# Layer-norm statistics in the load phase, constant fills of the key stacks, and a two-bank pipelined gating front in the FFN with normalisation split between VectorE and GpSimd

A Trainium2 kernel in raw Bass, reviewed for correctness before it was run.

## The reference

~~~python
import numpy as np
import jax
import jax.numpy as jnp
def _softmax(x, axis=-1):
    return jax.nn.softmax(x, axis=axis)
def _gelu(x):
    return jax.nn.gelu(x, approximate=True)
def _silu(x):
    return jax.nn.silu(x)
def _sigmoid(x):
    return jax.nn.sigmoid(x)
def _layernorm(x, axis=-1, eps=1e-05):
    m = jnp.mean(x, axis=axis, keepdims=True)
    v = jnp.var(x, axis=axis, keepdims=True)
    return (x - m) / jnp.sqrt(v + eps)
def _scatter_add(tgt, idx, src, axis=0):
    return tgt.at[idx].add(src)
def _segment_sum(src, seg, n):
    return jax.ops.segment_sum(src, seg, n)
kernel_name = 'mk_hybrid_d1_jaxref_r8_291142'
def setup_inputs(seed: int=0):
    np.random.seed(seed)
    _w = jnp.asarray
    def _L0_attn_a_setup():
        import jax, jax.numpy as jnp
        import numpy as np
        N_EMBD = 128
        N_HEADS = 16
        HEAD_DIM = N_EMBD // N_HEADS
        NUM_BUCKETS = 32
        MAX_DISTANCE = 64
        def _relative_position_bucket(relative_position):
            rp = jnp.maximum(-relative_position, 0)
            max_exact = NUM_BUCKETS // 2
            is_small = rp < max_exact
            rp_f = jnp.maximum(rp, 1).astype(jnp.float32)
            large = max_exact + (jnp.log(rp_f / max_exact) / np.log(MAX_DISTANCE / max_exact) * (NUM_BUCKETS - max_exact)).astype(jnp.int32)
            large = jnp.minimum(large, NUM_BUCKETS - 1)
            return jnp.where(is_small, rp, large)
        key = jax.random.key(seed)
        ks = jax.random.split(key, 10)
        B, S = (2, 256)
        std = 1.0 / np.sqrt(N_EMBD)
        inp = {'hidden_states': jax.random.normal(ks[0], (B, S, N_EMBD), dtype=jnp.float32), 'Wq': jax.random.normal(ks[1], (N_EMBD, N_EMBD), dtype=jnp.float32) * std, 'bq': jnp.zeros((N_EMBD,), jnp.float32), 'Wk': jax.random.normal(ks[2], (N_EMBD, N_EMBD), dtype=jnp.float32) * std, 'bk': jnp.zeros((N_EMBD,), jnp.float32), 'Wv': jax.random.normal(ks[3], (N_EMBD, N_EMBD), dtype=jnp.float32) * std, 'bv': jnp.zeros((N_EMBD,), jnp.float32), 'Wo': jax.random.normal(ks[4], (N_EMBD, N_EMBD), dtype=jnp.float32) * std, 'bo': jnp.zeros((N_EMBD,), jnp.float32), 'rel_bias': jax.random.normal(ks[5], (NUM_BUCKETS, N_HEADS), dtype=jnp.float32) * 0.1}
        return inp
    _L0_attn_a_in = _L0_attn_a_setup()
    def _L0_attn_b_setup():
        import jax, jax.numpy as jnp
        import numpy as np
        B, S, E, H = (4, 256, 128, 16)
        HD = E // H
        key = jax.random.key(seed)
        ks = jax.random.split(key, 5)
        scale = 1.0 / np.sqrt(E)
        x = jax.random.normal(ks[0], (B, S, E), dtype=jnp.float32)
        Wqkv = jax.random.uniform(ks[1], (E, 3 * E), dtype=jnp.float32, minval=-scale, maxval=scale)
        bqkv = jax.random.uniform(ks[2], (3 * E,), dtype=jnp.float32, minval=-scale, maxval=scale)
        Wout = jax.random.uniform(ks[3], (E, E), dtype=jnp.float32, minval=-scale, maxval=scale)
        bout = jax.random.uniform(ks[4], (E,), dtype=jnp.float32, minval=-scale, maxval=scale)
        return {'x': x, 'Wqkv': Wqkv, 'bqkv': bqkv, 'Wout': Wout, 'bout': bout}
    _L0_attn_b_in = _L0_attn_b_setup()
    def _L0_ffn_setup():
        import jax, jax.numpy as jnp
        import numpy as np
        TEMPERATURE = 1.0
        TOPK = 2
        key = jax.random.key(seed)
        ks = jax.random.split(key, 6)
        S, B, H, F, E = (256, 4, 128, 512, 8)
        x = jax.random.normal(ks[0], (S, B, H), dtype=jnp.float32)
        gate_w = jax.random.normal(ks[1], (E, H), dtype=jnp.float32) * (1.0 / np.sqrt(H))
        w1 = jax.random.normal(ks[2], (E, H, F), dtype=jnp.float32) * (1.0 / np.sqrt(H))
        b1 = jnp.zeros((E, F), dtype=jnp.float32)
        w2 = jax.random.normal(ks[3], (E, F, H), dtype=jnp.float32) * (1.0 / np.sqrt(F))
        b2 = jnp.zeros((E, H), dtype=jnp.float32)
        return {'x': x, 'gate_w': gate_w, 'w1': w1, 'b1': b1, 'w2': w2, 'b2': b2}
    _L0_ffn_in = _L0_ffn_setup()
    _d = {'L0_attn_a_hidden_states': _L0_attn_a_in['hidden_states'], 'L0_attn_a_Wq': _L0_attn_a_in['Wq'], 'L0_attn_a_bq': _L0_attn_a_in['bq'], 'L0_attn_a_Wk': _L0_attn_a_in['Wk'], 'L0_attn_a_bk': _L0_attn_a_in['bk'], 'L0_attn_a_Wv': _L0_attn_a_in['Wv'], 'L0_attn_a_bv': _L0_attn_a_in['bv'], 'L0_attn_a_Wo': _L0_attn_a_in['Wo'], 'L0_attn_a_bo': _L0_attn_a_in['bo'], 'L0_attn_a_rel_bias': _L0_attn_a_in['rel_bias'], 'L0_attn_b_Wqkv': _L0_attn_b_in['Wqkv'], 'L0_attn_b_bqkv': _L0_attn_b_in['bqkv'], 'L0_attn_b_Wout': _L0_attn_b_in['Wout'], 'L0_attn_b_bout': _L0_attn_b_in['bout'], 'L0_ffn_gate_w': _L0_ffn_in['gate_w'], 'L0_ffn_w1': _L0_ffn_in['w1'], 'L0_ffn_b1': _L0_ffn_in['b1'], 'L0_ffn_w2': _L0_ffn_in['w2'], 'L0_ffn_b2': _L0_ffn_in['b2']}
    _x0 = _d['L0_attn_a_hidden_states']
    _d['L0_attn_a_hidden_states'] = jax.random.normal(jax.random.fold_in(jax.random.key(seed), 1), (16, 512, 128), dtype=_x0.dtype)
    del _x0
    return _d
def reference(L0_attn_a_hidden_states, L0_attn_a_Wq, L0_attn_a_bq, L0_attn_a_Wk, L0_attn_a_bk, L0_attn_a_Wv, L0_attn_a_bv, L0_attn_a_Wo, L0_attn_a_bo, L0_attn_a_rel_bias, L0_attn_b_Wqkv, L0_attn_b_bqkv, L0_attn_b_Wout, L0_attn_b_bout, L0_ffn_gate_w, L0_ffn_w1, L0_ffn_b1, L0_ffn_w2, L0_ffn_b2):
    def _L0_attn_a_ref(hidden_states, Wq, bq, Wk, bk, Wv, bv, Wo, bo, rel_bias):
        import jax, jax.numpy as jnp
        import numpy as np
        N_EMBD = 128
        N_HEADS = 16
        HEAD_DIM = N_EMBD // N_HEADS
        NUM_BUCKETS = 32
        MAX_DISTANCE = 64
        def _relative_position_bucket(relative_position):
            rp = jnp.maximum(-relative_position, 0)
            max_exact = NUM_BUCKETS // 2
            is_small = rp < max_exact
            rp_f = jnp.maximum(rp, 1).astype(jnp.float32)
            large = max_exact + (jnp.log(rp_f / max_exact) / np.log(MAX_DISTANCE / max_exact) * (NUM_BUCKETS - max_exact)).astype(jnp.int32)
            large = jnp.minimum(large, NUM_BUCKETS - 1)
            return jnp.where(is_small, rp, large)
        B, S, _ = hidden_states.shape
        def shape(x):
            return x.reshape(B, S, N_HEADS, HEAD_DIM).transpose(0, 2, 1, 3)
        scale = 1.0 / np.sqrt(HEAD_DIM)
        q = shape(hidden_states @ Wq + bq)
        k = shape(hidden_states @ Wk + bk)
        v = shape(hidden_states @ Wv + bv)
        scores = jnp.einsum('bhqd,bhkd->bhqk', q * scale, k)
        ctx = jnp.arange(S)[:, None]
        mem = jnp.arange(S)[None, :]
        bucket = _relative_position_bucket(mem - ctx)
        position_bias = rel_bias[bucket].transpose(2, 0, 1)[None]
        scores = scores + position_bias * 8.0
        attn = jax.nn.softmax(scores.astype(jnp.float32), axis=-1).astype(scores.dtype)
        ctx_out = jnp.einsum('bhqk,bhkd->bhqd', attn, v)
        ctx_out = ctx_out.transpose(0, 2, 1, 3).reshape(B, S, N_EMBD)
        return ctx_out @ Wo + bo
    def _L0_attn_b_ref(x, Wqkv, bqkv, Wout, bout):
        import jax, jax.numpy as jnp
        import numpy as np
        B, S, E, H = (4, 256, 128, 16)
        HD = E // H
        b, s, e = x.shape
        qkv = x @ Wqkv + bqkv
        qkv = qkv.reshape(b, s, H, 3 * HD)
        q, k, v = (qkv[..., :HD], qkv[..., HD:2 * HD], qkv[..., 2 * HD:])
        scores = jnp.einsum('bqhd,bkhd->bhqk', q, k) / jnp.sqrt(jnp.float32(HD))
        attn = jax.nn.softmax(scores, axis=-1)
        out = jnp.einsum('bhqk,bkhd->bqhd', attn, v).reshape(b, s, e)
        return out @ Wout + bout
    def _L0_ffn_ref(x, gate_w, w1, b1, w2, b2):
        import jax, jax.numpy as jnp
        import numpy as np
        TEMPERATURE = 1.0
        TOPK = 2
        s, b, h = x.shape
        x_flat = x.reshape(s * b, h)
        logits = x_flat @ gate_w.T
        probs = jax.nn.softmax(logits / TEMPERATURE, axis=-1)
        topk_probs, topk_idx = jax.lax.top_k(probs, TOPK)
        hidden = jax.nn.relu(jnp.einsum('th,ehf->tef', x_flat, w1) + b1[None])
        all_out = jnp.einsum('tef,efh->teh', hidden, w2) + b2[None]
        gathered = jnp.take_along_axis(all_out, topk_idx[:, :, None], axis=1)
        y_flat = jnp.sum(gathered * topk_probs[:, :, None], axis=1)
        return y_flat.reshape(s, b, h)
    x = L0_attn_a_hidden_states
    x = x + _L0_attn_a_ref(_layernorm(x, axis=-1), L0_attn_a_Wq, L0_attn_a_bq, L0_attn_a_Wk, L0_attn_a_bk, L0_attn_a_Wv, L0_attn_a_bv, L0_attn_a_Wo, L0_attn_a_bo, L0_attn_a_rel_bias)
    x = x + _L0_ffn_ref(_layernorm(x, axis=-1), L0_ffn_gate_w, L0_ffn_w1, L0_ffn_b1, L0_ffn_w2, L0_ffn_b2)
    x = x + _L0_attn_b_ref(_layernorm(x, axis=-1), L0_attn_b_Wqkv, L0_attn_b_bqkv, L0_attn_b_Wout, L0_attn_b_bout)
    x = x + _L0_ffn_ref(_layernorm(x, axis=-1), L0_ffn_gate_w, L0_ffn_w1, L0_ffn_b1, L0_ffn_w2, L0_ffn_b2)
    return x
_drawn_inputs = setup_inputs
def setup_inputs(seed=0):
    import zlib
    import numpy as np
    out = dict(_drawn_inputs(seed))
    spreads = {'L0_attn_a_bq': (0.0, 0.1),
     'L0_attn_a_bk': (0.0, 0.1),
     'L0_attn_a_bv': (0.0, 0.1),
     'L0_attn_a_bo': (0.0, 0.1),
     'L0_ffn_b1': (0.0, 0.1),
     'L0_ffn_b2': (0.0, 0.1)}
    factors = {}
    for name, (base, spread) in spreads.items():
        noise = np.random.default_rng([zlib.crc32(name.encode()), seed]).standard_normal(out[name].shape)
        drawn = base * np.exp(spread * noise) if base else spread * noise
        out[name] = jnp.asarray(drawn.astype(out[name].dtype))
    for name, factor in factors.items():
        out[name] = (out[name] * factor).astype(out[name].dtype)
    return out
~~~

## The kernel before

This version passed the check below.

Parts that the change does not touch are left out, as marked.

~~~python
import concourse.bass as bass
from concourse import mybir
from contextlib import ExitStack
import numpy as np
F32 = mybir.dt.float32
BF16 = mybir.dt.bfloat16
I32 = mybir.dt.int32
ALU = mybir.AluOpType
ACT = mybir.ActivationFunctionType
AX = mybir.AxisListType
BATCH, SEQ, EMBD = 16, 512, 128
P = 128
TILES = SEQ // P
HEADS, HEAD_DIM = 16, 8
GROUPS, GROUP = 4, 4
EXPERTS, FFN_DIM = 8, 512
FFN_CHUNKS = FFN_DIM // P
BUCKETS, MAX_DISTANCE = 32, 64
LN_EPS = 1e-5
PARTS = 3
PROD_ROWS = PARTS * PARTS * HEAD_DIM
CONST_ROW = PROD_ROWS
MAX_ROW = 96
A_ROWS = MAX_ROW
B_ROWS = MAX_ROW + PARTS
BAND = P + MAX_DISTANCE
CHUNK_TILES = 16
CHUNKS = BATCH * TILES // CHUNK_TILES
SLOT_TILES = (2 * CHUNK_TILES * P - EXPERTS) // P + EXPERTS
RING = 4
AHEAD = 5
LOADS = 4
V_COLS = HEAD_DIM + 1
class Step:
    def __init__(self, first, stride=0, reg=None):
        self.first, self.stride, self.reg = first, stride, reg
    def at(self, count):
        base = count(self.first)
        if self.reg is None:
            return base
        rate = count(self.first + self.stride) - base
        return base + rate * self.reg
def wait(eng, sem, value):
    if isinstance(value, int) and value <= 0:
        return
    eng.wait_ge(sem, value)
class Sems:
    def __init__(self, nc):
        self.nc, self.held = nc, []
    def new(self, name):
        self.held.append(self.nc.alloc_semaphore(name))
        return self.held[-1]
    def clear(self):
        self.nc.clear_and_free_semaphores(self.held)
        self.nc.all_engine_barrier()
        self.held = []
def wait_apart(eng, sem, value, passed):
    eng.wait_ge(sem, value)
    eng.sem_inc(passed, 1)
def bias_buckets(limit):
# ... lines 61 to 65 left out
    return np.where(d < exact, d, np.minimum(large, BUCKETS - 1))
def tokens(x, first):
    if isinstance(first, int):
        return x[:, first:first + TILES]
    return x[:, bass.ds(first, TILES)]
def words(stack):
    return stack.rearrange("p h q -> p (h q)").bitcast(F32)
def load_phase(nc, sems, x_dram, x_sb, mv_all, ident, sorted_dram):
    with ExitStack() as ctx:
        stats = ctx.enter_context(nc.sbuf_tensor("ld_stats", [P, TILES, 6], F32))
        mv = ctx.enter_context(nc.sbuf_tensor("ld_mv", [P, TILES, 2], F32))
        x_loaded = [sems.new(f"ld_x_loaded{i}") for i in range(LOADS)]
        stats_done = sems.new("ld_stats_done")
        mv_done = sems.new("ld_mv_done")
        mv_kept = sems.new("ld_mv_kept")
        passed = sems.new("ld_passed")
        zeros = ctx.enter_context(nc.sbuf_tensor("ld_zeros", [P, SLOT_TILES, EMBD], F32))
        zeroed = sems.new("ld_zeroed")
        zeros_stored = sems.new("ld_zeros_stored")
        ident_done = sems.new("ld_ident_done")
        x_tiles = x_dram.rearrange("b (t p) e -> p (b t) e", p=P)
        with nc.Block() as block:
            @block.sync
            def _(sp):
                n = BATCH * TILES // LOADS
# ... lines 91 to 97 left out
            @block.gpsimd
            def _(pool):
                nc.gpsimd.memset(zeros[:], 0.0).then_inc(zeroed, 1)
                nc.gpsimd.memset(ident[:], 0.0).then_inc(zeroed, 1)
                pool.wait_ge(zeroed, 2)
                nc.gpsimd.affine_select(out=ident[:], in_=ident[:], compare_op=ALU.not_equal, fill=1.0, base=0,
                                        pattern=[[-1, P]], channel_multiplier=1).then_inc(ident_done, 1)
                pool.wait_ge(ident_done, 1)
            @block.vector
            def _(dve):
                for i in range(LOADS):
                    dve.wait_ge(x_loaded[i], 16)
                    with dve.Fori(i * BATCH // LOADS, (i + 1) * BATCH // LOADS) as b:
                        x_b = tokens(x_sb, b * TILES)
                        for t in range(TILES):
                            nc.vector.bn_stats(stats[:, t, :], x_b[:, t, :]).then_inc(stats_done, 1)
                        wait_apart(dve, stats_done, (b + 1) * TILES, passed)
                        for t in range(TILES):
                            nc.vector.bn_aggr(mv[:, t, :], stats[:, t, :]).then_inc(mv_done, 1)
                        wait_apart(dve, mv_done, (b + 1) * TILES, passed)
                        nc.vector.tensor_copy(tokens(mv_all, b * TILES), mv[:]).then_inc(mv_kept, 1)
                        dve.wait_ge(mv_kept, b + 1)
class Norm:
    def __init__(self, nc, sems, ctx, tag, mv_all, rstd):
        self.nc, self.mv_all, self.rstd = nc, mv_all, rstd
        self.var = ctx.enter_context(nc.sbuf_tensor(tag + "_var", [P, BATCH * TILES], F32))
        self.root = ctx.enter_context(nc.sbuf_tensor(tag + "_root", [P, BATCH * TILES], F32))
        self.var_ready = sems.new(tag + "_var_ready")
        self.root_ready = sems.new(tag + "_root_ready")
        self.chain = sems.new(tag + "_rstd_chain")
    def on_scalar(self, act):
        act.wait_ge(self.var_ready, 1)
        self.nc.scalar.activation(self.root[:], self.var[:], ACT.Sqrt).then_inc(self.root_ready, 1)
    def on_vector(self, dve):
        nc, var, root, rstd = self.nc, self.var, self.root, self.rstd
        nc.vector.tensor_scalar(var[:], self.mv_all[:, :, 1], LN_EPS, None, ALU.add).then_inc(self.var_ready, 1)
        dve.wait_ge(self.root_ready, 1)
        nc.vector.reciprocal(rstd[:], root[:]).then_inc(self.chain, 1)
        dve.wait_ge(self.chain, 1)
        nc.vector.tensor_tensor(root[:], rstd[:], rstd[:], ALU.mult).then_inc(self.chain, 1)
        dve.wait_ge(self.chain, 2)
        nc.vector.tensor_tensor(root[:], root[:], var[:], ALU.mult).then_inc(self.chain, 1)
        dve.wait_ge(self.chain, 3)
        nc.vector.tensor_scalar(root[:], root[:], -0.5, 1.5, ALU.mult, ALU.add).then_inc(self.chain, 1)
        dve.wait_ge(self.chain, 4)
        nc.vector.tensor_tensor(rstd[:], rstd[:], root[:], ALU.mult).then_inc(self.chain, 1)
        dve.wait_ge(self.chain, 5)
STAGE_LAG = {"front": 2, "A": 1, "B": 0, "tail": -1}
SLOTS = HEADS
SPARE_USES = [
# ... lines 148 to 151 left out
SCALAR_SIDE = [
# ... lines 153 to 155 left out
VECTOR_SIDE = [
# ... lines 157 to 163 left out
REST_SLOTS = {5: 0, 7: 1}
LAST_PART_SLOTS = {6: 0, 8: 1}
# ... lines 166 to 177 left out
def attention_phase(nc, sems, tag, x_sb, mv_all, rstd, ident, w_dram, rel_bias):
    scale = float(1.0 / np.sqrt(HEAD_DIM))
    biased = rel_bias is not None
    with ExitStack() as ctx:
        def sb(name, shape, dt=F32):
            return ctx.enter_context(nc.sbuf_tensor(tag + name, shape, dt))
# ... lines 184 to 210 left out
        a_ps = ctx.enter_context(nc.psum_tensor(tag + "a_ps", [P, TILES, SEQ], F32))
        b_ps = ctx.enter_context(nc.psum_tensor(tag + "b_ps", [P, 2, SEQ], F32))
        o_ps = ctx.enter_context(nc.psum_tensor(tag + "o_ps", [P, SEQ], F32))
        spare = ctx.enter_context(nc.psum_tensor(tag + "spare", [P, SEQ], F32))
        parts_dram = [nc.dram_tensor(f"{tag}parts_{n}", (EMBD, PARTS, SEQ), BF16, kind="Internal").ap() for n in "qk"]
# ... lines 216 to 219 left out
        with nc.Block() as block:
# ... lines 221 to 232 left out
                sp.dma_start(bv_dst, w_dram["bv"]).then_inc(weights_loaded, 16)
                sp.dma_start(bo_rows[:], w_dram["bo"]).then_inc(weights_loaded, 16)
                sp.wait_ge(weights_loaded, 16 * 8)
            @block.gpsimd
            def _(pool):
                if not biased:
                    for i in range(2):
                        nc.gpsimd.memset(words(k_stack[i][64:MAX_ROW]), 0.0).then_inc(filled, 1)
                        pool.wait_ge(filled, i + 1)
            @block.scalar
            def _(act):
                norm.on_scalar(act)
            @block.vector
            def _(dve):
                norm.on_vector(dve)
                if not biased:
                    for i in range(2):
                        nc.vector.memset(words(q_stack[i][64:MAX_ROW]), 0.0)
                nc.vector.memset(o_ps[:], 0.0)
                nc.vector.memset(v_stage[:, :, :, HEAD_DIM:V_COLS], 1.0)
                for i in range(2):
                    nc.vector.memset(k_stack[i][MAX_ROW:B_ROWS], 1.0)
                dve.wait_ge(weights_loaded, 16 * 8)
                nc.vector.tensor_scalar(qk_bias[:, 0:1], qk_bias[:, 0:1], scale, None, ALU.mult)
        x_normed = sem("x_normed")
        spare_full = sem("spare_full")
        spare_free = sem("spare_free")
        high_ready = sem("high_ready")
        rest_ready = sem("rest_ready")
        mid_ready = sem("mid_ready")
        parts_ready = sem("parts_ready")
# ... lines 264 to 284 left out
        PAIRS = HEADS * TILES // 2
# ... lines 286 to 293 left out
        with nc.Block() as block:
            @block.sync
            def _(sp):
                def load_stacks(which, h):
                    for i in range(PARTS):
# ... lines 299 to 302 left out
                        q_rows = parts_dram[0].rearrange("(h d) j n -> d j h n", d=HEAD_DIM)
                        sp.dma_start(k_stack[which][rows, heads, :], k_rows[:, heads, :]).then_inc(stack_loaded[h], 16)
                        for j in range(PARTS):
                            dst = q_stack[which][row + j:row + j + PARTS * (HEAD_DIM - 1) + 1:PARTS, heads, :]
# ... lines 307 to 312 left out
                def step(st, par, on):
                    if on("A"):
                        wait(sp, b_full, st.at(lambda s: HEADS * TILES * s))
                        load_stacks(1 - par, 1)
                    if on("B"):
                        store_max(par, 1, st.at(lambda s: 6 * s + 6))
                    if on("A"):
                        wait_apart(sp, stack_loaded[1], st.at(lambda s: 16 * per_half * (s + 2)), passed)
                    if on("front"):
                        for i in range(2):
                            sp.wait_ge(parts_ready, st.at(lambda s: 2 * (s + 2) + i + 1))
                            sp.dma_start(parts_dram[i], parts[i][:]).then_inc(parts_stored, 16)
                        wait_apart(sp, parts_stored, st.at(lambda s: 32 * (s + 3)), passed)
                        wait(sp, b_full, st.at(lambda s: HEADS * TILES * s + half * TILES))
                        load_stacks(par, 0)
                    if on("A"):
                        store_max(1 - par, 0, st.at(lambda s: 6 * (s + 1) + 3))
                    if on("front"):
                        wait_apart(sp, stack_loaded[0], st.at(lambda s: 16 * per_half * (s + 3)), passed)
                steps(sp, step)
                for h in range(2):
                    sp.wait_ge(stack_loaded[h], 16 * per_half * BATCH)
                    sp.wait_ge(max_stored[h], 16 * PARTS * BATCH)
            @block.tensor
            def _(pe):
                def use_spare(st, what):
                    wait(pe, spare_free, st.at(lambda s: spare_index(what)(s) - 1))
                def transposes(out, src, rows):
                    for t in range(TILES):
                        last = nc.tensor.transpose(out[0:rows, t * P:(t + 1) * P], src(t), ident[:])
                    return last
                def spare_use(st, what, par):
# ... lines 345 to 353 left out
                    elif what == "xT":
                        pe.wait_ge(x_normed, st.at(lambda s: s + 3))
                        use_spare(st, what)
                        last = transposes(spare, lambda t: x_norm[:, t, :], P)
# ... lines 358 to 381 left out
                def value_products(st, par, on, slot):
# ... lines 383 to 386 left out
                    if c == 0:
# ... lines 388 to 391 left out
                        pe.wait_ge(v_ready, st.at(lambda s: s - lag + 1))
                        wait(pe, heads_kept, st.at(lambda s: GROUPS * (s - lag) + g))
                    for j in range(GROUP):
                        h = GROUP * g + j
# ... lines 396 to 399 left out
                def step(st, par, on):
                    for slot in range(SLOTS):
# ... lines 402 to 405 left out
                        for c in range(TILES):
                            if on("A"):
                                if c % 2 == 0:
                                    wait(pe, max_taken, st.at(lambda s: PAIRS * (s + 1) + 2 * slot + c // 2 - 1))
                                last = nc.tensor.matmul(a_ps[:, c, :],
                                                        q_stack[1 - par][0:A_ROWS, slot, c * P:(c + 1) * P],
# ... lines 412 to 414 left out
                            if on("B"):
                                wait(pe, exp_done, st.at(lambda s: HEADS * TILES * s + TILES * slot + c - 1))
                                nc.tensor.matmul(b_ps[:, c % 2, :],
                                                 k_stack[par][0:B_ROWS, slot, c * P:(c + 1) * P],
# ... lines 419 to 620 left out
def setup_bias(nc, sems, tag, probs, work_a, work_b, q_stack, k_stack, band, rel_bias, spare):
# ... lines 622 to 625 left out
    with ExitStack() as ctx:
        def sb(name, shape, dt=F32):
            return ctx.enter_context(nc.sbuf_tensor(tag + name, shape, dt))
# ... lines 629 to 641 left out
        factors_dram = nc.dram_tensor(tag + "factors_dram", (HEADS, deltas), F32, kind="Internal").ap()
        const_dram = nc.dram_tensor(tag + "const_dram", (HEADS, PARTS * TILES, SEQ), BF16, kind="Internal").ap()
# ... lines 644 to 659 left out
        with nc.Block() as block:
            @block.sync
            def _(sp):
# ... lines 663 to 677 left out
                for which in range(2):
                    sp.dma_start(q_stack[which][CONST_ROW:CONST_ROW + PARTS * TILES, :, :],
                                 const_dram.rearrange("h r q -> r h q")).then_inc(rows_loaded, 16)
                    for i in range(PARTS):
                        row = CONST_ROW + i * TILES
                        sp.dma_start(k_stack[which][row:row + TILES, :, :], tile_is).then_inc(rows_loaded, 16)
                sp.wait_ge(rows_loaded, 16 * 2 * (1 + PARTS))
            @block.gpsimd
            def _(pool):
                for i in range(2):
                    nc.gpsimd.memset(words(k_stack[i][64:MAX_ROW]), 0.0).then_inc(stacks_filled, 1)
                    pool.wait_ge(stacks_filled, i + 1)
                nc.gpsimd.memset(flip, 0.0).then_inc(flip_steps, 1)
                pool.wait_ge(flip_steps, 1)
                nc.gpsimd.affine_select(out=flip, in_=flip, compare_op=ALU.not_equal, fill=1.0, base=-(P - 1),
                                        pattern=[[1, P]], channel_multiplier=1).then_inc(flip_steps, 1)
                pool.wait_ge(flip_steps, 2)
                nc.gpsimd.memset(tile_is, 1.0).then_inc(flip_steps, 1)
                pool.wait_ge(flip_steps, 3)
                nc.gpsimd.affine_select(out=tile_is, in_=tile_is, compare_op=ALU.is_ge, fill=0.0, base=0,
                                        pattern=[[0, HEADS], [1, SEQ]], channel_multiplier=-P).then_inc(tiles_marked, 1)
                pool.wait_ge(tiles_marked, 1)
                nc.gpsimd.affine_select(out=tile_is, in_=tile_is, compare_op=ALU.is_ge, fill=0.0, base=P - 1,
                                        pattern=[[0, HEADS], [-1, SEQ]], channel_multiplier=P).then_inc(tiles_marked, 1)
            @block.scalar
            def _(act):
                act.wait_ge(run_ready, 1)
                nc.scalar.activation(factors, factors, ACT.Exp).then_inc(factors_ready, 1)
            @block.tensor
            def _(pe):
                pe.wait_ge(flip_steps, 2)
                pe.wait_ge(flipped_loaded, 16)
                for n in range(HEADS * BAND // SEQ):
                    if n:
                        pe.wait_ge(band_kept, n)
                    nc.tensor.matmul(spare[:], flip, flipped[:, n * SEQ:(n + 1) * SEQ],
                                     start=True, stop=True).then_inc(band_full, 1)
            @block.vector
            def _(dve):
                links = [0]
                def link(instruction):
                    links[0] += 1
                    instruction.then_inc(chain, 1)
                    dve.wait_ge(chain, links[0])
                dve.wait_ge(bias_loaded, 16)
                link(nc.vector.tensor_scalar(by_head, by_head, 8.0, None, ALU.mult))
# ... lines 724 to 729 left out
                for i in range(2):
                    nc.vector.memset(words(q_stack[i][64:MAX_ROW]), 0.0).then_inc(q_filled, 1)
                link(nc.vector.memset(const, 0.0))
                for c in range(TILES):
# ... lines 734 to 743 left out
                nc.vector.tensor_tensor(const_parts[:, 2], rest, const_parts[:, 1],
                                        ALU.subtract).then_inc(const_ready, 1)
                for n in range(HEADS * BAND // SEQ):
                    dve.wait_ge(band_full, n + 1)
                    nc.vector.tensor_copy(band[:].rearrange("p h q -> p (h q)")[:, n * SEQ:(n + 1) * SEQ],
                                          spare[:]).then_inc(band_kept, 1)
def ffn_phase(nc, sems, tag, x_sb, mv_all, rstd, ident, rows_dram, gate_w, w1, b1, w2, b2, out_dram):
    with ExitStack() as ctx:
        def sb(name, shape, dt=F32):
            return ctx.enter_context(nc.sbuf_tensor(tag + name, shape, dt))
        def sem(name):
            return sems.new(tag + name)
        def ps(name, banks):
            return ctx.enter_context(nc.psum_tensor(tag + name, [P, banks, SEQ], F32))
# ... lines 758 to 771 left out
        ALL_TILES = BATCH * TILES
# ... lines 773 to 799 left out
        xs_dram, ys_dram = rows_dram
        weights_loaded = [sem(f"weights_loaded{e}") for e in range(EXPERTS)]
        small_loaded = sem("small_loaded")
        bias_loaded = sem("bias_loaded")
        gate_full = sem("gate_full")
        gate_kept = sem("gate_kept")
        marks = sem("marks")
        marks_v = sem("marks_v")
        x_normed = sem("x_normed")
        xT_full = sem("xT_full")
        xT_kept = sem("xT_kept")
        logits_full = sem("logits_full")
        logits_less = sem("logits_less")
        gate_exp = sem("gate_exp")
        chain = sem("chain")
        picked = sem("picked")
        counted = sem("counted")
        routed = sem("routed")
        experts_ready = sem("experts_ready")
# ... lines 819 to 824 left out
        upT_full = sem("upT_full")
        relu_done = sem("relu_done")
        down_full = sem("down_full")
        ys_ready = sem("ys_ready")
        combined = sem("combined")
        out_stored = sem("out_stored")
        passed = sem("passed")
        FRONTS = [(0, 1), (1, CHUNKS)]
        front_ps = [(gate_ps[:, 0], up_ps[:, 0], up_ps[:, 1]), (down_ps[:, 0], upT_ps[:, 0], upT_ps[:, 1])]
        def front_batches(f):
            return [c * CHUNK_TILES // TILES for c in FRONTS[f]]
        xT_before = [BATCH + c * SLOT_TILES for c in range(CHUNKS + 1)]
        def slot_steps(c, step, begin=lambda c, st, s0: None):
            first, last = RING + 2, SLOT_TILES - 1 - AHEAD
            assert (last - first + 1) % RING == 0
            def on_at(s):
                return lambda ahead: 0 <= s + ahead < SLOT_TILES
            def run(eng):
                for s in range(-2, first):
# ... lines 844 to 870 left out
        with nc.Block() as block:
            @block.sync
            def _(sp):
# ... lines 874 to 886 left out
                def step(eng, c, st, s0, on):
                    if on(AHEAD):
                        sp.wait_ge(xT_full, st.at(lambda s: xT_before[c] + s + AHEAD - RING + 1))
                        load(st, c, AHEAD, number(c, AHEAD)(s0) % RING)
                    if on(-1):
# ... lines 892 to 894 left out
                for c in range(CHUNKS):
# ... lines 896 to 898 left out
                    if c:
                        sp.wait_ge(xT_full, xT_before[c])
                    for s in range(AHEAD - 2):
                        load(Step(s), c, 0, number(c, 0)(s) % RING)
# ... lines 903 to 905 left out
                if out_dram is not None:
                    out_tiles = out_dram.rearrange("b (t p) e -> p (b t) e", p=P)
                    for c in range(CHUNKS):
                        sp.wait_ge(combined, c + 1)
                        span = slice(c * CHUNK_TILES, (c + 1) * CHUNK_TILES)
                        sp.dma_start(out_tiles[:, span, :], x_sb[:, span, :]).then_inc(out_stored, 16)
                    sp.wait_ge(out_stored, 16 * CHUNKS)
            @block.gpsimd
            def _(pool):
                links = [0]
                def link(instruction):
                    links[0] += 1
                    instruction.then_inc(marks, 1)
                    pool.wait_ge(marks, links[0])
                link(nc.gpsimd.memset(ones[:], 1.0))
                link(nc.gpsimd.memset(before[:], 1.0))
# ... lines 922 to 927 left out
                def scatter(c):
                    pool.wait_ge(routed, min(c, 1) + 1)
                    for t in range(CHUNK_TILES):
                        for i in range(2):
# ... lines 932 to 935 left out
                def gather(c):
                    for i in range(RING):
                        pool.wait_ge(ys_stored[i], 16 * (((c + 1) * SLOT_TILES + RING - 1 - i) // RING))
                    wait(pool, combined, c - 1)
                    for t in range(CHUNK_TILES):
                        for i in range(2):
                            nc.gpsimd.indirect_dma_start(
                                out=results[:, c % 2, i, t, :], out_offset=None, in_=ys_dram[c % 2],
                                in_offset=bass.IndirectOffsetOnAxis(ap=slots(c, i, t), axis=0)
                            ).then_inc(gathered[c], 16)
                scatter(0)
                scatter(1)
                for c in range(CHUNKS):
                    gather(c)
                    if c + 2 < CHUNKS:
                        scatter(c + 2)
            @block.tensor
            def _(pe):
                pe.wait_ge(small_loaded, 16)
                nc.tensor.transpose(gate_ps[:, 0, 0:EXPERTS], gate_rows[:],
                                    ident[0:EXPERTS, 0:EXPERTS]).then_inc(gate_full, 1)
                pe.wait_ge(gate_kept, 1)
                pe.wait_ge(marks, 4)
                def front(f):
                    logits, in_front, in_tile = front_ps[f]
                    lo, hi = front_batches(f)
                    for q in range(lo, hi):
                        pe.wait_ge(x_normed, q + 1)
                        wait(pe, xT_kept, q)
                        for t in range(TILES):
                            last = nc.tensor.transpose(xT_ps[:, 0, t * P:(t + 1) * P],
                                                       x_norm[:, q * TILES + t, :], ident[:])
                        last.then_inc(xT_full, 1)
                        pe.wait_ge(xT_kept, q + 1)
                        for t in range(TILES):
                            col = ((q - lo) * TILES + t) * EXPERTS
                            last = nc.tensor.matmul(logits[:, col:col + EXPERTS],
                                                    x_normT[:, q % 2, t * P:(t + 1) * P], gate_sb[:],
                                                    start=True, stop=True)
                        last.then_inc(logits_full, 1)
                    pe.wait_ge(picked, f + 1)
                    choices = key[:, lo * TILES:hi * TILES, :].rearrange("p t e -> p (t e)")
                    n = (hi - lo) * TILES * EXPERTS
                    nc.tensor.matmul(in_front[:, 0:n], before[:], choices, start=True, stop=True)
                    nc.tensor.matmul(in_tile[:, 0:n], ones[:], choices, start=True, stop=True).then_inc(counted, 1)
                up_expert, down_expert = {}, {}
                def begin(c, st, s0):
                    up_expert.update(experts(mybir.EngineType.PE, c, st, s0, 1))
                    down_expert.update(experts(mybir.EngineType.PE, c, st, s0, -1))
                def step(eng, c, st, s0, on):
                    if on(2) or on(1):
                        pe.wait_ge(xT_kept, st.at(lambda s: xT_before[c] + s + 2))
                    if on(2):
                        buffer = number(c, 2)(s0) % RING
                        pe.wait_ge(xs_loaded[buffer], st.at(lambda s: 16 * (ring_before(c, 2, buffer)(s) + 1)))
                        nc.tensor.transpose(xT_ps[:, 0, 0:P], xs[:, buffer, :], ident[:]).then_inc(xT_full, 1)
                    if on(1):
                        parity, e = number(c, 1)(s0) % 2, up_expert[s0]
                        nc.tensor.matmul(up_ps[:, parity, :], xsT[:, parity, :],
                                         w1_sb[:, bass.ds(e, 1), :].rearrange("p o n -> p (o n)"),
                                         start=True, stop=True).then_inc(up_full, 1)
                    if on(0):
                        parity = number(c, 0)(s0) % 2
# ... lines 999 to 1003 left out
                    if on(-1):
                        parity, e = number(c, -1)(s0) % 2, down_expert[s0]
                        pe.wait_ge(relu_done, st.at(lambda s: number(c, -1)(s) + 1))
                        wait(pe, ys_ready, st.at(lambda s: number(c, -1)(s) - 1))
                        for f in range(FFN_CHUNKS):
                            last = nc.tensor.matmul(down_ps[:, parity, 0:EMBD], hiddenT[:, parity, f * P:(f + 1) * P],
                                                    w2_sb[:, bass.ds(e, 1), f, :].rearrange("p o n -> p (o n)"),
                                                    start=(f == 0), stop=(f == FFN_CHUNKS - 1))
                        last.then_inc(down_full, 1)
                front(0)
                front(1)
                for e in range(EXPERTS):
                    pe.wait_ge(weights_loaded[e], 32)
                pe.wait_ge(experts_ready, 1)
                for c in range(CHUNKS):
                    slot_steps(c, step, begin)(pe)
            @block.scalar
            def _(act):
                norm.on_scalar(act)
                def front(f):
                    for q in range(*front_batches(f)):
                        wait(act, logits_full, q - 1)
                        act.wait_ge(xT_full, q + 1)
                        nc.scalar.copy(x_normT[:, q % 2, :], xT_ps[:, 0, :]).then_inc(xT_kept, 1)
                    act.wait_ge(logits_less, f + 1)
                    lo, hi = [b * TILES for b in front_batches(f)]
                    nc.scalar.activation(prob[:, lo:hi, :], left[:, lo:hi, :], ACT.Exp).then_inc(gate_exp, 1)
                def step(eng, c, st, s0, on):
                    if on(2):
                        parity = number(c, 2)(s0) % 2
                        act.wait_ge(xT_full, st.at(lambda s: xT_before[c] + s + 3))
                        wait(act, up_full, st.at(lambda s: number(c, 2)(s) - 1))
                        nc.scalar.copy(xsT[:, parity, :], xT_ps[:, 0, 0:P]).then_inc(xT_kept, 1)
                    if on(0):
                        parity = number(c, 0)(s0) % 2
                        act.wait_ge(upT_full, st.at(lambda s: number(c, 0)(s) + 1))
                        wait(act, down_full, st.at(lambda s: number(c, 0)(s) - 1))
                        nc.scalar.activation(hiddenT[:, parity, :], upT_ps[:, parity, :],
                                             ACT.Relu).then_inc(relu_done, 1)
                front(0)
                front(1)
                for c in range(CHUNKS):
                    slot_steps(c, step)(act)
            @block.vector
            def _(dve):
                norm.on_vector(dve)
                links = [0]
                def link(instruction):
                    links[0] += 1
                    instruction.then_inc(chain, 1)
                    dve.wait_ge(chain, links[0])
                dve.wait_ge(gate_full, 1)
                nc.vector.tensor_copy(gate_sb[:], gate_ps[:, 0, 0:EXPERTS]).then_inc(gate_kept, 1)
                dve.wait_ge(marks, 4)
                nc.vector.tensor_copy(slot_tile[:], slot_tile_int[:])
# ... lines 1059 to 1066 left out
                def front(f):
# ... lines 1068 to 1072 left out
                    prob_, left_, key_, place_ = [v[:, lo:hi, :] for v in (prob, left, key, place)]
                    pick_ = [v[:, lo:hi, :] for v in pick]
                    top_ = top[:, lo:hi, :]
                    best = top[:, lo:hi, 0]
                    def spread(v):
                        return v.broadcast_to(part)
                    def by_chunk(v):
                        return v.rearrange("p (c t) e -> p c t e", c=chunks)
                    wins = first_wins[:].rearrange("p (o e) -> p o e", o=1).broadcast_to(part)
                    for t in range(lo, hi):
                        last = nc.vector.tensor_scalar(x_norm[:, t, :], x_sb[:, t, :], mv_all[:, t, 0:1],
                                                       rstd[:, t:t + 1], ALU.subtract, ALU.mult)
                        if t % TILES == TILES - 1:
                            last.then_inc(x_normed, 1)
                    dve.wait_ge(logits_full, hi // TILES)
                    link(nc.vector.reduce_max(best, logits, AX.X))
                    nc.vector.tensor_tensor(left_, logits, spread(top_), ALU.subtract).then_inc(logits_less, 1)
                    dve.wait_ge(gate_exp, f + 1)
                    link(nc.vector.reduce_sum(best, prob_, AX.X))
                    link(nc.vector.reciprocal(best, best))
                    link(nc.vector.tensor_tensor(prob_, prob_, spread(top_), ALU.mult))
                    for i, p in enumerate((prob_, left_)):
                        if i:
# ... lines 1096 to 1132 left out
                    for i in range(2):
                        link(nc.vector.tensor_tensor(key_, pick_[i], place_, ALU.mult))
                        link(nc.vector.reduce_sum(slot_f[:, i, lo:hi], key_, AX.X))
                    nc.vector.tensor_copy(slot_of[:, :, lo:hi], slot_f[:, :, lo:hi]).then_inc(routed, 1)
                    dve.wait_ge(routed, f + 1)
                def find_experts():
# ... lines 1139 to 1150 left out
                def step(eng, c, st, s0, on):
                    if on(1):
                        parity, e = number(c, 1)(s0) % 2, up_expert[s0]
                        wait(dve, upT_full, st.at(lambda s: number(c, 1)(s) - 1))
                        dve.wait_ge(up_full, st.at(lambda s: number(c, 1)(s) + 1))
                        nc.vector.tensor_tensor(hidden[:, parity, :], up_ps[:, parity, :],
                                                b1_rows[:, bass.ds(e, 1), :].rearrange("p o n -> p (o n)"),
                                                ALU.add).then_inc(hidden_ready, 1)
                    if on(-1):
                        parity, buffer, e = number(c, -1)(s0) % 2, number(c, -1)(s0) % RING, down_expert[s0]
                        wait(dve, ys_stored[buffer], st.at(lambda s: 16 * ring_before(c, -1, buffer)(s)))
                        dve.wait_ge(down_full, st.at(lambda s: number(c, -1)(s) + 1))
                        nc.vector.tensor_tensor(ys[:, buffer, :], down_ps[:, parity, 0:EMBD],
# ... lines 1164 to 1184 left out
                                last = nc.vector.bn_stats(stats[:, t, :], x_sb[:, n, :])
                            else:
                                last = nc.vector.bn_aggr(mv_all[:, n, :], stats[:, t, :])
                        link(last)
                def step_and_combine(eng, c, st, s0, on):
                    step(eng, c, st, s0, on)
                    part = s0 - (SLOT_TILES + 1 - 6)
                    if c and st.reg is None and part >= 0:
                        combine(c - 1, part)
                front(0)
                front(1)
                find_experts()
                dve.wait_ge(bias_loaded, 32)
                for c in range(CHUNKS):
                    slot_steps(c, step_and_combine, begin)(dve)
                for part in range(6):
                    combine(CHUNKS - 1, part)
def hybrid(nc, x, wq, bq, wk, bk, wv, bv, wo, bo, rel_bias, wqkv, bqkv, wout, bout, gate_w, w1, b1, w2, b2, out):
    sems = Sems(nc)
    with ExitStack() as ctx:
        x_sb = ctx.enter_context(nc.sbuf_tensor("x_sb", [P, BATCH * TILES, EMBD], F32))
        mv_all = ctx.enter_context(nc.sbuf_tensor("mv_all", [P, BATCH * TILES, 2], F32))
        rstd = ctx.enter_context(nc.sbuf_tensor("rstd", [P, BATCH * TILES], F32))
        ident = ctx.enter_context(nc.sbuf_tensor("ident", [P, P], F32))
# ... lines 1209 to 1217 left out
        rows_dram = [[nc.dram_tensor(f"{n}_dram{i}", (SLOT_TILES * P, EMBD), F32, kind="Internal").ap()
# ... lines 1219 to 1235 left out
_INS = ["L0_attn_a_hidden_states", "L0_attn_a_Wq", "L0_attn_a_bq", "L0_attn_a_Wk", "L0_attn_a_bk", "L0_attn_a_Wv",
        "L0_attn_a_bv", "L0_attn_a_Wo", "L0_attn_a_bo", "L0_attn_a_rel_bias", "L0_attn_b_Wqkv", "L0_attn_b_bqkv",
        "L0_attn_b_Wout", "L0_attn_b_bout", "L0_ffn_gate_w", "L0_ffn_w1", "L0_ffn_b1", "L0_ffn_w2", "L0_ffn_b2"]
def kernel(**inputs):
# ... lines 1240 to 1245 left out
    for name in _INS:
        a = _np.ascontiguousarray(inputs[name])
        arrays[f"in_{name}"] = a
        args.append(nc.dram_tensor(f"in_{name}", a.shape, _mybir.dt.from_np(a.dtype), kind="ExternalInput").ap())
    out = nc.dram_tensor("out_0", (BATCH, SEQ, EMBD), _mybir.dt.from_np(_np.dtype("float32")),
# ... lines 1251 to 1255 left out
~~~

## The change

The load phase drops its device loop and its staging copy: each loaded quarter runs all its `bn_stats`, waits once, and then writes `bn_aggr` straight into `mv_all`. The ones rows of the key stacks are filled as packed 32-bit words, one stack per engine, which halves the element count. In the FFN, GpSimd normalises batches 4 to 15 while VectorE handles 0 to 3. TensorE alternates transposes between two PSUM banks, so batch q is transposed before the logits of batch q-1, and the first front's counting is interleaved into the second front's batches.

~~~diff
--- before.py
+++ after.py
@@ -29,8 +29,9 @@
 SLOT_TILES = (2 * CHUNK_TILES * P - EXPERTS) // P + EXPERTS
 RING = 4
 AHEAD = 5
 LOADS = 4
+ONES_WORD = float(np.array([0x3F803F80], np.uint32).view(np.float32)[0])
 V_COLS = HEAD_DIM + 1
 class Step:
     def __init__(self, first, stride=0, reg=None):
         self.first, self.stride, self.reg = first, stride, reg
@@ -71,15 +72,11 @@
 def words(stack):
     return stack.rearrange("p h q -> p (h q)").bitcast(F32)
 def load_phase(nc, sems, x_dram, x_sb, mv_all, ident, sorted_dram):
     with ExitStack() as ctx:
-        stats = ctx.enter_context(nc.sbuf_tensor("ld_stats", [P, TILES, 6], F32))
-        mv = ctx.enter_context(nc.sbuf_tensor("ld_mv", [P, TILES, 2], F32))
+        stats = ctx.enter_context(nc.sbuf_tensor("ld_stats", [P, BATCH * TILES, 6], F32))
         x_loaded = [sems.new(f"ld_x_loaded{i}") for i in range(LOADS)]
         stats_done = sems.new("ld_stats_done")
-        mv_done = sems.new("ld_mv_done")
-        mv_kept = sems.new("ld_mv_kept")
-        passed = sems.new("ld_passed")
         zeros = ctx.enter_context(nc.sbuf_tensor("ld_zeros", [P, SLOT_TILES, EMBD], F32))
         zeroed = sems.new("ld_zeroed")
         zeros_stored = sems.new("ld_zeros_stored")
         ident_done = sems.new("ld_ident_done")
@@ -106,18 +103,15 @@
             @block.vector
             def _(dve):
                 for i in range(LOADS):
                     dve.wait_ge(x_loaded[i], 16)
-                    with dve.Fori(i * BATCH // LOADS, (i + 1) * BATCH // LOADS) as b:
-                        x_b = tokens(x_sb, b * TILES)
-                        for t in range(TILES):
-                            nc.vector.bn_stats(stats[:, t, :], x_b[:, t, :]).then_inc(stats_done, 1)
-                        wait_apart(dve, stats_done, (b + 1) * TILES, passed)
-                        for t in range(TILES):
-                            nc.vector.bn_aggr(mv[:, t, :], stats[:, t, :]).then_inc(mv_done, 1)
-                        wait_apart(dve, mv_done, (b + 1) * TILES, passed)
-                        nc.vector.tensor_copy(tokens(mv_all, b * TILES), mv[:]).then_inc(mv_kept, 1)
-                        dve.wait_ge(mv_kept, b + 1)
+                    piece = range(i * BATCH * TILES // LOADS, (i + 1) * BATCH * TILES // LOADS)
+                    for n in piece:
+                        last = nc.vector.bn_stats(stats[:, n, :], x_sb[:, n, :])
+                    last.then_inc(stats_done, 1)
+                    dve.wait_ge(stats_done, i + 1)
+                    for n in piece:
+                        nc.vector.bn_aggr(mv_all[:, n, :], stats[:, n, :])
 class Norm:
     def __init__(self, nc, sems, ctx, tag, mv_all, rstd):
         self.nc, self.mv_all, self.rstd = nc, mv_all, rstd
         self.var = ctx.enter_context(nc.sbuf_tensor(tag + "_var", [P, BATCH * TILES], F32))
@@ -238,8 +232,9 @@
                 if not biased:
                     for i in range(2):
                         nc.gpsimd.memset(words(k_stack[i][64:MAX_ROW]), 0.0).then_inc(filled, 1)
                         pool.wait_ge(filled, i + 1)
+                nc.gpsimd.memset(words(k_stack[1][MAX_ROW:B_ROWS]), ONES_WORD)
             @block.scalar
             def _(act):
                 norm.on_scalar(act)
             @block.vector
@@ -249,10 +244,9 @@
                     for i in range(2):
                         nc.vector.memset(words(q_stack[i][64:MAX_ROW]), 0.0)
                 nc.vector.memset(o_ps[:], 0.0)
                 nc.vector.memset(v_stage[:, :, :, HEAD_DIM:V_COLS], 1.0)
-                for i in range(2):
-                    nc.vector.memset(k_stack[i][MAX_ROW:B_ROWS], 1.0)
+                nc.vector.memset(words(k_stack[0][MAX_ROW:B_ROWS]), ONES_WORD)
                 dve.wait_ge(weights_loaded, 16 * 8)
                 nc.vector.tensor_scalar(qk_bias[:, 0:1], qk_bias[:, 0:1], scale, None, ALU.mult)
         x_normed = sem("x_normed")
         spare_full = sem("spare_full")
@@ -805,8 +799,9 @@
         gate_kept = sem("gate_kept")
         marks = sem("marks")
         marks_v = sem("marks_v")
         x_normed = sem("x_normed")
+        x_normed_g = sem("x_normed_g")
         xT_full = sem("xT_full")
         xT_kept = sem("xT_kept")
         logits_full = sem("logits_full")
         logits_less = sem("logits_less")
@@ -830,8 +825,9 @@
         out_stored = sem("out_stored")
         passed = sem("passed")
         FRONTS = [(0, 1), (1, CHUNKS)]
         front_ps = [(gate_ps[:, 0], up_ps[:, 0], up_ps[:, 1]), (down_ps[:, 0], upT_ps[:, 0], upT_ps[:, 1])]
+        xT_banks = [xT_ps[:, 0], down_ps[:, 1]]
         def front_batches(f):
             return [c * CHUNK_TILES // TILES for c in FRONTS[f]]
         xT_before = [BATCH + c * SLOT_TILES for c in range(CHUNKS + 1)]
         def slot_steps(c, step, begin=lambda c, st, s0: None):
@@ -942,8 +938,15 @@
                             nc.gpsimd.indirect_dma_start(
                                 out=results[:, c % 2, i, t, :], out_offset=None, in_=ys_dram[c % 2],
                                 in_offset=bass.IndirectOffsetOnAxis(ap=slots(c, i, t), axis=0)
                             ).then_inc(gathered[c], 16)
+                pool.wait_ge(norm.chain, 5)
+                for t in range(front_batches(1)[0] * TILES, BATCH * TILES):
+                    last = nc.gpsimd.tensor_scalar(x_norm[:, t, :], x_sb[:, t, :], mv_all[:, t, 0:1],
+                                                   rstd[:, t:t + 1], ALU.subtract, ALU.mult)
+                    if t % TILES == TILES - 1:
+                        last.then_inc(x_normed_g, 1)
+                pool.wait_ge(x_normed_g, BATCH - front_batches(1)[0])
                 scatter(0)
                 scatter(1)
                 for c in range(CHUNKS):
                     gather(c)
@@ -955,25 +958,30 @@
                 nc.tensor.transpose(gate_ps[:, 0, 0:EXPERTS], gate_rows[:],
                                     ident[0:EXPERTS, 0:EXPERTS]).then_inc(gate_full, 1)
                 pe.wait_ge(gate_kept, 1)
                 pe.wait_ge(marks, 4)
-                def front(f):
-                    logits, in_front, in_tile = front_ps[f]
+                def transposes(q):
+                    if q < front_batches(0)[1]:
+                        pe.wait_ge(x_normed, q + 1)
+                    else:
+                        pe.wait_ge(x_normed_g, q - front_batches(0)[1] + 1)
+                    wait(pe, xT_kept, q - 1)
+                    for t in range(TILES):
+                        last = nc.tensor.transpose(xT_banks[q % 2][:, t * P:(t + 1) * P],
+                                                   x_norm[:, q * TILES + t, :], ident[:])
+                    last.then_inc(xT_full, 1)
+                def logits(q):
+                    f = 0 if q < front_batches(0)[1] else 1
+                    pe.wait_ge(xT_kept, q + 1)
+                    for t in range(TILES):
+                        col = ((q - front_batches(f)[0]) * TILES + t) * EXPERTS
+                        last = nc.tensor.matmul(front_ps[f][0][:, col:col + EXPERTS],
+                                                x_normT[:, q % 2, t * P:(t + 1) * P], gate_sb[:],
+                                                start=True, stop=True)
+                    last.then_inc(logits_full, 1)
+                def count_rows(f):
+                    _, in_front, in_tile = front_ps[f]
                     lo, hi = front_batches(f)
-                    for q in range(lo, hi):
-                        pe.wait_ge(x_normed, q + 1)
-                        wait(pe, xT_kept, q)
-                        for t in range(TILES):
-                            last = nc.tensor.transpose(xT_ps[:, 0, t * P:(t + 1) * P],
-                                                       x_norm[:, q * TILES + t, :], ident[:])
-                        last.then_inc(xT_full, 1)
-                        pe.wait_ge(xT_kept, q + 1)
-                        for t in range(TILES):
-                            col = ((q - lo) * TILES + t) * EXPERTS
-                            last = nc.tensor.matmul(logits[:, col:col + EXPERTS],
-                                                    x_normT[:, q % 2, t * P:(t + 1) * P], gate_sb[:],
-                                                    start=True, stop=True)
-                        last.then_inc(logits_full, 1)
                     pe.wait_ge(picked, f + 1)
                     choices = key[:, lo * TILES:hi * TILES, :].rearrange("p t e -> p (t e)")
                     n = (hi - lo) * TILES * EXPERTS
                     nc.tensor.matmul(in_front[:, 0:n], before[:], choices, start=True, stop=True)
@@ -1009,23 +1017,25 @@
                             last = nc.tensor.matmul(down_ps[:, parity, 0:EMBD], hiddenT[:, parity, f * P:(f + 1) * P],
                                                     w2_sb[:, bass.ds(e, 1), f, :].rearrange("p o n -> p (o n)"),
                                                     start=(f == 0), stop=(f == FFN_CHUNKS - 1))
                         last.then_inc(down_full, 1)
-                front(0)
-                front(1)
+                for q in range(BATCH + 1):
+                    if q < BATCH:
+                        transposes(q)
+                    if q:
+                        logits(q - 1)
+                    if q == front_batches(0)[1] + 3:
+                        count_rows(0)
+                count_rows(1)
                 for e in range(EXPERTS):
                     pe.wait_ge(weights_loaded[e], 32)
                 pe.wait_ge(experts_ready, 1)
                 for c in range(CHUNKS):
                     slot_steps(c, step, begin)(pe)
             @block.scalar
             def _(act):
                 norm.on_scalar(act)
-                def front(f):
-                    for q in range(*front_batches(f)):
-                        wait(act, logits_full, q - 1)
-                        act.wait_ge(xT_full, q + 1)
-                        nc.scalar.copy(x_normT[:, q % 2, :], xT_ps[:, 0, :]).then_inc(xT_kept, 1)
+                def exponentials(f):
                     act.wait_ge(logits_less, f + 1)
                     lo, hi = [b * TILES for b in front_batches(f)]
                     nc.scalar.activation(prob[:, lo:hi, :], left[:, lo:hi, :], ACT.Exp).then_inc(gate_exp, 1)
                 def step(eng, c, st, s0, on):
@@ -1039,10 +1049,15 @@
                         act.wait_ge(upT_full, st.at(lambda s: number(c, 0)(s) + 1))
                         wait(act, down_full, st.at(lambda s: number(c, 0)(s) - 1))
                         nc.scalar.activation(hiddenT[:, parity, :], upT_ps[:, parity, :],
                                              ACT.Relu).then_inc(relu_done, 1)
-                front(0)
-                front(1)
+                for q in range(BATCH):
+                    wait(act, logits_full, q - 1)
+                    act.wait_ge(xT_full, q + 1)
+                    nc.scalar.copy(x_normT[:, q % 2, :], xT_banks[q % 2]).then_inc(xT_kept, 1)
+                    if q == front_batches(0)[1]:
+                        exponentials(0)
+                exponentials(1)
                 for c in range(CHUNKS):
                     slot_steps(c, step)(act)
             @block.vector
             def _(dve):
@@ -1078,13 +1093,8 @@
                         return v.broadcast_to(part)
                     def by_chunk(v):
                         return v.rearrange("p (c t) e -> p c t e", c=chunks)
                     wins = first_wins[:].rearrange("p (o e) -> p o e", o=1).broadcast_to(part)
-                    for t in range(lo, hi):
-                        last = nc.vector.tensor_scalar(x_norm[:, t, :], x_sb[:, t, :], mv_all[:, t, 0:1],
-                                                       rstd[:, t:t + 1], ALU.subtract, ALU.mult)
-                        if t % TILES == TILES - 1:
-                            last.then_inc(x_normed, 1)
                     dve.wait_ge(logits_full, hi // TILES)
                     link(nc.vector.reduce_max(best, logits, AX.X))
                     nc.vector.tensor_tensor(left_, logits, spread(top_), ALU.subtract).then_inc(logits_less, 1)
                     dve.wait_ge(gate_exp, f + 1)
@@ -1190,8 +1200,13 @@
                     step(eng, c, st, s0, on)
                     part = s0 - (SLOT_TILES + 1 - 6)
                     if c and st.reg is None and part >= 0:
                         combine(c - 1, part)
+                for t in range(front_batches(0)[1] * TILES):
+                    last = nc.vector.tensor_scalar(x_norm[:, t, :], x_sb[:, t, :], mv_all[:, t, 0:1],
+                                                   rstd[:, t:t + 1], ALU.subtract, ALU.mult)
+                    if t % TILES == TILES - 1:
+                        last.then_inc(x_normed, 1)
                 front(0)
                 front(1)
                 find_experts()
                 dve.wait_ge(bias_loaded, 32)
~~~

## The check

The check is the build for the chip, then a run in the instruction-level simulator with its race detector on. The run must end, and the outputs must be finite and agree with the reference within bounds. The ways it can end:

A. it passes
B. a data race: two accesses to the same memory (SBUF, PSUM or DRAM) that nothing orders, a PSUM bank conflict among them
C. a semaphore race: a wait that different increments can meet, or an increment or clear that is not ordered with a wait and can change what the wait sees
D. deadlock or hang: instructions wait on each other for ever, whether the build finds the cycle, the simulator stops, or the run times out
E. NaN or inf turns up in an output or on the way
F. wrong values: finite, but they differ from the reference by more than the check allows
G. a read of memory that was never written or still holds another tile's data, or an access out of bounds
H. the build refuses the kernel: no space, an operand or instruction that the hardware rules do not allow, or a check of the builder such as low-precision accumulation
I. the chip stops the program with an error

## The review, before the run

Constants: BATCH 16, TILES 4, CHUNKS 4. So `front_batches(0)` is [0, 4] and `front_batches(1)` is [4, 16].

**Load phase.** Only the last of 16 `bn_stats` in a piece increments `stats_done`, and `dve.wait_ge(stats_done, i + 1)` precedes the `bn_aggr` calls. VectorE is in order, and `combine` already uses the same last-only form. `stats` now has one row per tile, so nothing is reused. The final `bn_aggr` calls are unwaited, but the block ends there. The old kernel already left VectorE work such as the `qk_bias` scaling and the last `band` copy to the block's end. `stats` takes 1536 bytes per partition, so space is fine.

**Ones fill.** 0x3F803F80 is two bf16 ones and survives the float round trip exactly. Rows 96 to 98 hold 8192 bf16, or 4096 words. No DMA in the setup touches them, since the constant rows end at 83. The two engines fill different stacks.

The GpSimd memset carries no increment and no wait, while every earlier GpSimd memset had one. TensorE reads `k_stack[1]` only in the next block, so this rests on the block's end covering GpSimd as it does VectorE.

**Normalisation on GpSimd.** `pool.wait_ge(norm.chain, 5)` matches the fifth and last link, after which `rstd` is final. Twelve increments reach `x_normed_g`. TensorE waits for q - 4 + 1, that is 1 to 12, and the pool waits for 12 before any scatter reads `x_norm`. Each Q7 core works through its partitions in order, so the fourth instruction's completion covers the three before it. `x_normed` gets 4 increments for waits of 1 to 4. `combine` rewrites `x_sb` and `mv_all` only after `front(1)` has waited for `logits_full` 16, which follows every GpSimd read. Operands are SBUF fp32 with per-partition scalars and the arithmetic is unchanged, so routing should not move.

**PSUM.** `xT_banks` is `xT_ps[:, 0]` and `down_ps[:, 1]`. Second-front logits use `down_ps[:, 0]`, a separate 2 KiB bank; counts use `up_ps` and `upT_ps`; first-front logits use `gate_ps`. Transposes of q overwrite the bank of q-2, and `wait(pe, xT_kept, q - 1)` means copies 0 to q-2 have finished. The down products reuse `down_ps[:, 1]` only after `logits(15)` has waited for `xT_kept` 16. They begin with `start=(f == 0)`, so stale contents are overwritten.

**`x_normT`.** ScalarE's copy q waits for `logits_full` at q-1, so logits q-2 have released that half. `logits(q)` waits for `xT_kept` at q+1.

**Deadlock.**
- TensorE at q=4 issues transposes 4 (`xT_kept` 3) and logits 3 (`xT_kept` 4), giving `logits_full` 4 and `xT_full` 5.
- ScalarE copies q=4, then waits for `logits_less` 1, which VectorE gives after `logits_full` 4.
- TensorE goes on through logits 4 and transposes 6 on `xT_kept` 5, then waits for 6. That arrives once the exponentials are done.
- At q=7 `count_rows(0)` waits for `picked` 1, which needs only `gate_exp` 1, already given.
- `count_rows(1)` follows logits 15; ScalarE's second exponential follows its copy 15. No cycle.
- The totals of `xT_full`, `xT_kept` and `logits_full` stay at 16, so `xT_before` still holds.

**Build.** The GpSimd `tensor_scalar` with two pointer scalars touches no PSUM. `xT_banks[q % 2]` is a two-dimensional view, as the `front_ps` entries already are.

**Least trust:** the unsignalled GpSimd memset of `k_stack[1]`; next, the two-scalar `tensor_scalar` on GpSimd.

A 0.77, B 0.08, C 0.02, D 0.03, E 0.01, F 0.02, G 0.01, H 0.05, I 0.01

Forecast: A

## The result

The version passed the check.

## Why

No earlier try and no run with a part left out is shown. The explanation rests on the code, on the unchanged parts that passed before, and on the one pass.

**Two transpose banks.** `xT_banks = [xT_ps[:, 0], down_ps[:, 1]]` are two banks. Transposes q overwrite the bank of q-2, and `wait(pe, xT_kept, q - 1)` means that ScalarE's copies 0 to q-2 are done. TensorE has already passed that value: `logits(q - 2)`, which it issues before transposes q, waits for `xT_kept` q-1 too, so this order does not rest on the wait in `transposes` alone. The last reader of `down_ps[:, 1]` in the gating front is copy 15. `logits(15)` waits for `xT_kept` 16 before any expert product is issued, so the borrowed bank is free by then. Second-front logits use `down_ps[:, 0]`, another bank.

**The copies.** `x_normT` has two halves. Copy q waits for `logits_full` at q-1, so logits 0 to q-2 have been issued and completed before their half is overwritten.

**Place of the first count.** `count_rows(0)` runs at q = 7, after transposes 7 and logits 6. It waits for `picked` 1, which comes after `gate_exp` 1. At that point `xT_full` is 8 and `logits_full` is 7, so ScalarE can go no further than copy 7. `exponentials(0)` sits after copy 4, inside that limit. With `q == 8` there instead, ScalarE would have waited for `xT_full` 9, while TensorE waited in `count_rows(0)`: a deadlock.

**GpSimd before the scatters.** The normalisation stands before `scatter(0)`, and the wait printed in front of it is for `norm.chain` 5. The order matters. `scatter(0)` waits for `routed` 1, which VectorE gives at the end of `front(0)`, after the counts. TensorE issues those counts after transposes 7, which wait for `x_normed_g` 4. With `scatter(0)` placed first, GpSimd would have waited on a chain that needs its own later normalisation.

**Separate semaphores.** VectorE gives `x_normed` 4 increments, and GpSimd gives `x_normed_g` 12. The waits are 1 to 4 and `q - 4 + 1`, that is 1 to 12. With one shared semaphore, GpSimd's increments could have met a wait meant for VectorE's batches.

**Late writers.** `combine` rewrites `x_sb` and `mv_all` after `front(1)` has waited for `logits_full` 16. Those logits follow every transpose, and each transpose of batches 4 to 15 follows its GpSimd increment.

**Load phase.** `stats` now has a row for every tile, so no row is reused. The last `bn_stats` of a piece increments `stats_done`, and `dve.wait_ge(stats_done, i + 1)` stands before the `bn_aggr` calls.

**Ones rows.** `ONES_WORD` is two bf16 ones in one 32-bit word. A plain 1.0 written through `words(...)` would be 0x3F800000, which leaves every even-numbered element zero.

**Not settled.** The GpSimd memset of `k_stack[1]` has no increment, and the last `bn_aggr` calls have no wait. The detector was on and accepted both, which fits the block's end ordering engines. No printed line states that rule. The increment of `picked` and the waits around `key` and `counted` on VectorE are in left-out lines.

## On a chip

A chip run is not shown. Nothing printed settles whether GpSimd rounds this fp32 `tensor_scalar` exactly as VectorE did, which could move a near-tied expert choice, or what a block's end waits for on GpSimd. The Trainium skill's "GPSIMD Engine Reference" supports one increment per four instructions, since each core takes its own partitions in order and completion needs all eight cores.

## The review in hindsight

The forecast was right. The deciding work was the PSUM paragraph together with the walk from q = 4 to q = 7. The first shows that the down products reuse `down_ps[:, 1]` only after `logits(15)` has waited for `xT_kept` 16, and the second shows that `exponentials(0)` is reached before `count_rows(0)` needs it.

The deadlock walk has one gap. It does not use the place of GpSimd's normalisation before `scatter(0)`, although the first front's counts now stand behind transposes 7 and so behind `x_normed_g` 4. The review's GpSimd paragraph does say that the pool waits for 12 before any scatter, but not that the reverse order would deadlock. The code order closes this: the loop stands after the wait for `norm.chain` 5 and before `scatter(0)`. The review also gives no order for `key`, which TensorE reads in the delayed count and VectorE later rewrites; the lines that decide this are left out.

Its least-trusted place, the unsignalled GpSimd memset, was sensibly kept at a small chance, because it had noticed that earlier VectorE work already relied on the block's end.

## What to carry to other kernels

When a count or a reduction is moved into the middle of a pipelined loop, work out how far every other engine can run while the moved wait is pending, and check that the signal it needs is issued within that reach. When work moves to another engine, give it its own semaphore where its increments could otherwise meet a wait meant for the first engine's work, and check that it stands before any wait in its new engine's queue which now depends on it. When a PSUM bank is borrowed, find its last reader by number and the wait that stands before the owner's first write.
